# A change to a kernel

A Trainium2 kernel in raw Bass. Each change is traced through the code before it is run; then its result is given, and at the end why.

## The inputs

From the reference program:

~~~python
kernel_name = 'mk_gps_d1_gnn_r8_11a605'
~~~

The reference program's inputs, by name, type and shape:

~~~text
x: float32 [6250, 256]
src: int32 [106250]
dst: int32 [106250]
edge_attr_3: float32 [106250, 3]
L0_gnn_W: float32 [256, 256]
L0_gnn_a_src: float32 [8, 32]
L0_gnn_a_dst: float32 [8, 32]
L0_gnn_edge_W: float32 [256, 3]
L0_gnn_edge_b: float32 [256]
L0_gnn_bias: float32 [256]
L0_mix_W_qkv: float32 [256, 768]
L0_mix_b_qkv: float32 [768]
L0_mix_W_out: float32 [256, 256]
L0_mix_b_out: float32 [256]
L0_ffn_Wr: float32 [256, 8]
L0_ffn_br: float32 [8]
L0_ffn_ln_g: float32 [8, 256]
L0_ffn_ln_b: float32 [8, 256]
L0_ffn_W1: float32 [8, 256, 1024]
L0_ffn_b1: float32 [8, 1024]
L0_ffn_W2: float32 [8, 1024, 256]
L0_ffn_b2: float32 [8, 256]
~~~

## The kernel

This version passes the check below. Parts that the changes do not touch are left out, as marked.

~~~python
from contextlib import ExitStack
import numpy as np
import concourse.bass as bass
from concourse import mybir
F32 = mybir.dt.float32
I32 = mybir.dt.int32
BF16 = mybir.dt.bfloat16
ALU = mybir.AluOpType
ACT = mybir.ActivationFunctionType
AX = mybir.AxisListType
P = 128
N = 6250
C = 256
NT = -(-N // P)
NP = NT * P
LAST = N - (NT - 1) * P
HEADS, HD = 8, 32
E = 106250
EG = -(-E // P)
EP = EG * P
ROW = C + 2 * HEADS
REC = 32
CAP = 36
GS = 4
GMAX = CAP // GS
FRONT = 4
SO = 8
DC = 64
X = 8
FH = 1024
FT = 256
# ... lines 32 to 35 left out
class Chain:
    def __init__(self, eng, sem, per=0):
        self.eng, self.sem, self.per, self.base, self.k = eng, sem, per, 0, 0
    def tile(self, t):
        self.base, self.k = t * self.per, 0
    def end(self):
        assert self.k == self.per, self.k
    def step(self, ins):
        ins.then_inc(self.sem, 1)
        self.k += 1
    def wait(self):
        self.eng.wait_ge(self.sem, self.base + self.k)
    def run(self, ins):
        self.step(ins)
        self.wait()
def after(eng, sem, value):
    if not isinstance(value, int) or value > 0:
        eng.wait_ge(sem, value)
def gate(eng, sem, value, passed):
    after(eng, sem, value)
    eng.sem_inc(passed, 1)
# ... lines 57 to 61 left out
def steps(eng, n, step, ring=2):
# ... lines 63 to 70 left out
def bc(ap, axis, n):
    shape = list(ap.shape)
    shape.insert(axis, n)
    return ap.unsqueeze(axis).to_broadcast(shape)
def at_tile(buf, t):
    return buf[:, bass.ds(t, 1), :].rearrange("p a c -> p (a c)")
# ... lines 77 to 83 stand in the diff
    v.wait_ge(mm, 1)
    ch.run(v.tensor_copy(tot, total[:, 0:c]))
    if pad is not None:
        pad(tot)
    ch.run(v.tensor_tensor_scan(off, ones[:, 0:c], tot, 0.0, ALU.mult, ALU.add))
# ... lines 89 to 102 stand in the diff
    ys = nc.dram_tensor("ys", [FMAX * FT, C], F32).ap()
    with ExitStack() as top:
        def sb(name, shape, dt=F32, ctx=top):
            return ctx.enter_context(nc.sbuf_tensor(name, shape, dt))
        def sem(name, ctx=top):
            return ctx.enter_context(nc.semaphore(name))
        def recycled(names, ctx):
            made = [nc.alloc_semaphore(name=name) for name in names]
            def clear():
                nc.clear_and_free_semaphores(made)
                nc.all_engine_barrier()
            ctx.callback(clear)
            return made
        psum = top.enter_context(nc.psum_tensor("psum", [P, 8 * 512], F32))
        bank = [psum[:, 512 * i:512 * i + 512] for i in range(8)]
        ident = sb("ident", [P, P])
        tri = sb("tri", [P, P])
        ones = sb("ones", [P, P])
        iota = sb("iota", [P, P])
        eps = sb("eps", [P, 1])
# ... lines 123 to 129 stand in the diff
        over = sb("over", [P, 1], I32)
        mask = sb("mask", [P, NT, CAP])
        ew = sb("ew", [P, 4, C], BF16)
# ... lines 133 to 136 left out
        passed = sem("passed")
        with ExitStack() as ph:
# ... lines 139 to 152 left out
            cen = sb("cen", [P, 6], ctx=ph)
            erow = sb("erow", [P, C], ctx=ph)
            esel = sb("esel", [P, 3], ctx=ph)
# ... lines 156 to 191 stand in the diff
                                         (bvc[:], bv_in), (wout[:], wout_in.rearrange(rows, p=P)), (bout[:], bout_in),
                                         (gbias[:], gbias_in), (whs[:, :, 0:C], whT_in.rearrange(rows, p=P)),
# ... lines 194 to 225 stand in the diff
                                          start=(o == 0), stop=(o == 1), skip_group_check=True)
                        for o in range(2):
                            pe.matmul(bank[1][:, 0:C], bvrep[:, o, :], wout[:, o, :], start=(o == 0), stop=(o == 1),
                                      skip_group_check=True)
                        for ic in range(2):
                            for o in range(2):
# ... lines 232 to 272 stand in the diff
                        ch.run(v.tensor_scalar(cen[:], cen[:], -1.0 / C, None, ALU.mult))
                        for o in range(2):
                            for a in range(2):
                                ch.step(v.tensor_scalar(wqk[:, o, a, :], wqk[:, o, a, :], cen[:, 2 * o + a:2 * o + a + 1], None, ALU.add))
                            ch.step(v.tensor_scalar(bqk[:, o, :], bqk[:, o, :], cen[:, 4 + o:5 + o], None, ALU.add))
# ... lines 278 to 283 stand in the diff
                        ch.run(v.tensor_copy(epart[:, 2, :], erest[:]))
                        ch.run(v.tensor_scalar(erest[:], epart[:, 0, :], esel[:, 0:1], None, ALU.mult))
# ... lines 286 to 290 left out
                        v.wait_ge(prep_mm, 1)
                        ch.step(v.tensor_copy(wmo[:].rearrange("p o c -> p (o c)"), bank[0][:]))
                        ch.step(v.tensor_copy(whs[:, :, C:ROW], bank[2][:, 0:32].rearrange("p (o c) -> p o c", o=2)))
# ... lines 294 to 335 stand in the diff
                        gi = info[:, :, 0]
                        ch.run(v.tensor_scalar(slots, dmax[:], float(GS + 1), float(CAP), ALU.max, ALU.min))
                        ch.run(v.tensor_scalar(groups, slots, float(GS - 1), None, ALU.add))
# ... lines 339 to 368 left out
                        slot = bc(iota[:, 0:CAP], 1, NT)
                        past = onehot[:, 0:NT * CAP].rearrange("p (t s) -> p t s", t=NT)
                        ch.step(v.tensor_tensor(mask[:], slot, bc(lead, 2, CAP), ALU.is_lt))
# ... lines 372 to 424 stand in the diff
                tab = sb("tab", [P, 2, ROW], ctx=nd)
                qk = sb("qk", [P, 2, 2, C], ctx=nd)
# ... lines 427 to 437 left out
                c_ln, c_post, c_act, c_end = (sem(s, nd) for s in ("c_ln", "c_post", "c_act", "c_end"))
                ld_x, x_ready, var_ready, sd_ready, xn_ready, xt_mm, xt_ready, q_mm, h_mm, m_mm = (
                    sem(s, nd) for s in ("ld_x", "x_ready", "var_ready", "sd_ready", "xn_ready", "xt_mm",
                                         "xt_ready", "q_mm", "h_mm", "m_mm"))
                qk_ready, k2_ready, q4_ready, k2n_ready, k4_ready, g_mm, q2n_ready, m_added = (
                    sem(s, nd) for s in ("qk_ready", "k2_ready", "q4_ready", "k2n_ready", "k4_ready", "g_mm",
                                         "q2n_ready", "m_added"))
                tab_ready, zero_ready, ss_ready, rs_ready, gt_ready, kv_mm = (
                    sem(s, nd) for s in ("tab_ready", "zero_ready", "ss_ready", "rs_ready", "gt_ready", "kv_mm"))
                st_zero = sem("st_zero", nd)
                st_tab = [sem(f"st_tab{i}", nd) for i in range(2)]
                st_q = [sem(f"st_q{i}", nd) for i in range(2)]
                XT, QP, HP, MP, GP, CP = bank[0], bank[1], bank[2], bank[3], bank[4], bank[5]
                with nc.Block() as block:
                    @block.sync
                    def _(sp):
                        v3 = x[0:(NT - 1) * P, :].rearrange("(t p) c -> p t c", p=P)
                        for a in range(4):
                            sp.dma_start(xm[:, 12 * a:12 * a + 12, :], v3[:, 12 * a:12 * a + 12, :]).then_inc(ld_x, 16)
                        sp.wait_ge(x_ready, 1)
                        sp.dma_start(xm[0:LAST, NT - 1, :], x[(NT - 1) * P:N, :]).then_inc(ld_x, 16)
                        sp.wait_ge(zero_ready, 1)
                        sp.dma_start(xs.rearrange("(r p) c -> p r c", p=P), bc(zero[:, 0:C], 1, (FMAX + 2) * FT // P)).then_inc(st_zero, 16)
                        sp.dma_start(ys.rearrange("(r p) c -> p r c", p=P), bc(zero[:, 0:C], 1, FMAX * FT // P)).then_inc(st_zero, 16)
                        def store(t, b):
                            after(sp, tab_ready, t + 1)
                            sp.dma_start(table[bass.ds(t * P, P), :], tab[:, b, :]).then_inc(st_tab[b], 16)
                            after(sp, q2n_ready, t + 1)
                            sp.dma_start(q2d[bass.ds(t * P, P), :], q2r[:, b, :]).then_inc(st_q[b], 16)
# ... lines 467 to 473 left out
                    def _(pe):
# ... lines 475 to 477 left out
                        def project(t, b):
                            after(pe, xn_ready, t + 1)
                            after(pe, xt_ready, t)
                            for o in range(2):
                                mm = pe.transpose(XT[:, P * o:P * o + P], xn[:, b, P * o:P * o + P], ident[:])
                            mm.then_inc(xt_mm, 1)
                            for ps, w, width, free, done in (
# ... lines 485 to 489 left out
                                for o in range(2):
                                    mm = pe.matmul(ps[:, 0:width], xT[:, b, P * o:P * o + P], w[:, o, :],
                                                   start=(o == 0), stop=(o == 1))
                                mm.then_inc(done, 1)
                        def sums(t, b, n):
                            after(pe, k2n_ready, t + 1)
                            after(pe, k4_ready, t + 1)
                            for o in range(2):
# ... lines 498 to 501 left out
                                mm = pe.matmul(CP[:, 2 + o:3 + o], k4[0:n, b, P * o:P * o + P], ones[0:n, 0:1],
                                               start=False, stop=False, skip_group_check=True)
                            mm.then_inc(g_mm, 1)
                        def step(t, b):
                            if not (isinstance(t, int) and t == NT):
                                project(t, b)
                            if not (isinstance(t, int) and t == 0):
                                sums(t - 1, 1 - b, LAST if isinstance(t, int) and t == NT else P)
                        steps(pe, NT + 1, step)
                        pe.wait_ge(gt_ready, 1)
                        for cb in range(2):
                            for o in range(2):
                                mm = pe.matmul(XT[:, C * cb:C * cb + C], gts[:, o, P * cb:P * cb + P], wmo[:, o, :],
# ... lines 515 to 517 left out
                    def _(act):
                        def first(t, b):
# ... lines 520 to 536 left out
                        def step(t, b):
                            if not (isinstance(t, int) and t == NT):
                                first(t, b)
                            if not (isinstance(t, int) and t == 0):
                                squares(t - 1, 1 - b)
# ... lines 542 to 589 left out
                        def step(t, b):
                            if not (isinstance(t, int) and t == NT):
                                first(t, b)
                            if not (isinstance(t, int) and t == 0):
                                second(t - 1, 1 - b)
# ... lines 595 to 609 left out
        with ExitStack() as ed:
# ... lines 611 to 628 left out
            with ExitStack() as eb:
# ... lines 630 to 639 left out
                RT = [bank[4].bitcast(BF16), bank[5].bitcast(BF16)]
                AC = [bank[6], bank[7]]
# ... lines 642 to 653 left out
                    def _(sp):
                        def store(t, b):
                            after(sp, oo_ready, t + 1)
                            sp.dma_start(aggs[bass.ds(t * P, P), :], oo[:, b, :]).then_inc(st_oo[b], 16)
                        steps(sp, NT, store)
                        sp.wait_ge(st_oo[0], 16 * 25)
                        sp.wait_ge(st_oo[1], 16 * 24)
# ... lines 661 to 874 left out
                    def _(sp):
                        def tile(t, j):
                            sp.dma_start(oo[:, 0, :], aggs[bass.ds(t * P, P), :]).then_inc(ld_row, 16)
                            after(sp, row_done, j + 1)
                            sp.dma_start(aggs[bass.ds(t * P, P), :], oo[:, 1, :]).then_inc(st_row, 16)
                            after(sp, st_row, 16 * j + 16)
                            sp.sem_inc(passed, 1)
                        over_tiles(sp, tile)
# ... lines 883 to 916 left out
                    def _(act):
                        def chunk(q):
                            after(act, turned, q + 1)
                            act.copy(recT[:, 0, 0:SG, :].rearrange("p k e -> p (k e)"), RT[0][:, 0:SG * P]).then_inc(rec_ready, 1)
                            after(act, al_ready, q + 1)
                            act.activation(pr[:, 0, 0:(SO + 1) * HEADS], al[:, 0, 0:(SO + 1) * HEADS], ACT.Exp).then_inc(exp_ready, 1)
                        over_tiles(act, lambda t, j: over_chunks(act, t, chunk))
# ... lines 924 to 992 left out
        with ExitStack() as ro:
# ... lines 994 to 1008 left out
            both = sb("both", [P, X * NT], ctx=ro)
# ... lines 1010 to 1027 left out
            QT, MX, UT, LG = bank[0], bank[1], bank[2], bank[3]
            with nc.Block() as block:
                @block.sync
                def _(sp):
                    sp.dma_start(wr[:], wr_in.rearrange("(o p) c -> p o c", p=P)).then_inc(ld_wr, 16)
                    sp.dma_start(br[:], br_in).then_inc(ld_wr, 16)
                    def load(t, b):
                        after(sp, q_mm, t - 1)
                        sp.dma_start(qrow[:, b, :], q2d[bass.ds(t * P, P), :]).then_inc(ld_q[b], 16)
                    steps(sp, NT, load)
# ... lines 1038 to 1078 left out
                    def step(t, b):
                        if not (isinstance(t, int) and t == NT):
                            mix(t, b)
                        if not (isinstance(t, int) and t == 0):
                            router(t - 1, 1 - b)
# ... lines 1084 to 1089 left out
                def _(act):
                    def first(t, b):
# ... lines 1092 to 1102 left out
                    def step(t, b):
                        if not (isinstance(t, int) and t == NT):
                            first(t, b)
                        if not (isinstance(t, int) and t == 0):
                            second(t - 1, 1 - b)
# ... lines 1108 to 1118 left out
                def _(v):
                    ln = Chain(v, c_ln, 6)
                    def first(t, b):
# ... lines 1122 to 1148 left out
                    def step(t, b):
                        if not (isinstance(t, int) and t == NT):
                            first(t, b)
                        if not (isinstance(t, int) and t == 0):
                            second(t - 1, 1 - b)
# ... lines 1154 to 1157 left out
                    top, tmp = small[:, 1, :], small[:, 2, :]
# ... lines 1159 to 1163 left out
                    v.sem_inc(ex_in, 1)
# ... lines 1165 to 1184 left out
                    v.sem_inc(cnt_ready, 1)
                    def pad(tot):
# ... lines 1187 to 1190 left out
                        ch.run(v.tensor_copy(tot, int_a[:]))
                        ch.run(v.tensor_tensor_scan(small[:, 3, 0:X], ones[:, 0:X], tot, 0.0, ALU.mult, ALU.add))
                        ch.run(v.tensor_copy(xinfo[:, X, 0:1], small[:, 3, X - 1:X]))
# ... lines 1194 to 1200 stand in the diff
                        ch.run(v.tensor_reduce(tmp, over(hot[:]), AX.X, ALU.add))
                        ch.run(v.tensor_copy(xplace[:, :, k], tmp))
                    v.sem_inc(place_ready, 1)
        with ExitStack() as ff:
# ... lines 1205 to 1214 left out
            ld_b, ld_xr, x_mm, xt_ready, h_mm, gelu_done, y_mm, y_out, y_stored, st_y, w_used, y_free, y_rows = (
                sem("f_" + s, ff) for s in ("ld_b", "ld_xr", "x_mm", "xt_ready", "h_mm", "gelu_done", "y_mm", "y_out",
                                            "y_stored", "st_y", "w_used", "y_free", "y_rows"))
            ld_w = [sem(f"f_ld_w{i}", ff) for i in range(2)]
            FM = FH // P
            HB = bank[1:5]
# ... lines 1221 to 1223 left out
            with nc.Block() as block:
                @block.sync
                def _(sp):
                    def rows(i):
                        return xs[bass.ds(i * FT, FT), :].rearrange("(r p) c -> p r c", p=P)
                    sp.sem_inc(y_stored, 1)
                    sp.dma_start(xr[:], rows(0)).then_inc(ld_xr, 16)
                    for dst, src in ((fb1[:], b1_in), (fb2[:].rearrange("p e c -> p (e c)"), b2_in), (lng[:], lng_in),
                                     (lnb[:], lnb_in)):
                        sp.dma_start(dst, src).then_inc(ld_b, 16)
# ... lines 1234 to 1236 left out
                    with sp.Fori(0, n) as i:
# ... lines 1238 to 1240 left out
                        sp.dma_start(ys[bass.ds(i * FT, FT), :].rearrange("(r p) c -> p r c", p=P), yo[:]).then_inc(st_y, 16)
                        after(sp, st_y, (i + 1) * 16)
                        sp.sem_inc(y_stored, 1)
# ... lines 1244 to 1246 left out
                def _(pool):
                    for e in range(X):
                        after(pool, w_used, e - 1)
                        pool.dma_start(fw1[:, e % 2, :, :], w1[e].rearrange("(o p) f -> p o f", p=P)).then_inc(ld_w[e % 2], 16)
                        pool.dma_start(fw2[:, e % 2, :, :], w2[e].rearrange("(m p) c -> p m c", p=P)).then_inc(ld_w[e % 2], 16)
                @block.tensor
                def _(pe):
                    def turn(i):
                        after(pe, ld_xr, (i + 1) * 16)
                        for o in range(2):
                            for r in range(2):
                                mm = pe.transpose(bank[0][:, FT * o + P * r:FT * o + P * r + P], xr[:, r, P * o:P * o + P], ident[:])
                        mm.then_inc(x_mm, 1)
                    turn(0)
                    for e in range(X):
                        n, before = tiles_of(pe, e)
                        pe.wait_ge(ld_w[e % 2], 32 * (e // 2 + 1))
                        with pe.Fori(0, n) as c:
                            i = pe.snap(before + c)
                            after(pe, xt_ready, i + 1)
                            for m in range(FM):
                                after(pe, gelu_done, i * FM + m + 1)
                                for o in range(2):
                                    mm = pe.matmul(HB[m % 4][:, 0:FT], fw1[:, e % 2, o, P * m:P * m + P], xT[:, o, :],
# ... lines 1271 to 1273 left out
                            for r in range(2):
                                if r == 0:
                                    after(pe, y_free, i + 1)
                                for m in range(FM):
                                    if r == 0:
                                        after(pe, gelu_done, i * FM + m + 5)
                                    mm = pe.matmul(bank[5 + r][:, 0:C], hT[:, m, P * r:P * r + P], fw2[:, e % 2, m, :],
# ... lines 1281 to 1284 left out
                def _(act):
                    act.sem_inc(gelu_done, 4)
                    act.wait_ge(ld_b, 64)
                    for e in range(X):
                        n, before = tiles_of(act, e)
                        with act.Fori(0, n) as c:
                            i = act.snap(before + c)
                            for m in range(FM):
                                after(act, h_mm, i * FM + m + 1)
                                act.activation(hT[:, m, :], HB[m % 4][:, 0:FT], ACT.Gelu,
                                               bias=fb1[:, FM * e + m:FM * e + m + 1]).then_inc(gelu_done, 1)
                @block.vector
                def _(v):
# ... lines 1298 to 1335 left out
                def _(pool):
                    def fetch(t, b):
                        after(pool, o_ready, t - R + 1)
                        pool.tensor_copy(cidx[:, b, :], at_tile(xplace, t)).then_inc(c_pool, 1)
                        gate(pool, c_pool, t + 1, passed)
                        for k in range(2):
                            pool.indirect_dma_start(yrow[:, b, k, :], None, ys,
                                                    bass.IndirectOffsetOnAxis(ap=cidx[:, b, k:k + 1], axis=0)).then_inc(ld_y[b], 16)
                    steps(pool, NT, fetch, R)
# ... lines 1345 to 1353 left out
                    def step(t, b):
                        after(v, st_o[b], 4 * (t - b))
                        add(t, b)
                    steps(v, NT, step, R)
                @block.sync
                def _(sp):
                    def store(t, b):
                        after(sp, o_ready, t + 1)
                        if isinstance(t, int) and t == NT - 1:
                            sp.dma_start(out[t * P:N, :], orow[0:LAST, b, :]).then_inc(st_o[b], 16)
                        else:
                            sp.dma_start(out[bass.ds(t * P, P), :], orow[:, b, :]).then_inc(st_o[b], 16)
                    steps(sp, NT, store, R)
                    for b in range(R):
                        sp.wait_ge(st_o[b], 16 * (NT // R + (b < NT % R)))
# ... lines 1369 to 1375 left out
        pad = np.full((EP - E,) + v.shape[1:], fill, v.dtype)
# ... lines 1377 to 1413 left out
~~~

## The check

Each version is built for the chip and then run in the instruction-level simulator with its race detector on. The run must end, and the outputs must be finite and agree with the reference within bounds. A version can fail by a data race, a semaphore race, a deadlock, NaN or inf, wrong values, a read of memory that it has not written, or a refusal by the build. The simulator fills memory that was never written with NaN and refuses most reads of bytes that still belong to an earlier tile.

## Change 1, to the kernel above

~~~diff
--- before.py
+++ after.py
@@ -77,7 +77,7 @@
 def places(v, ch, mm, onehot, scan, small, below, total, ones, classes, pad):
     c = classes
     cnt, tot, off, row = small[:, 0, 0:c], small[:, 4, 0:c], small[:, 5, 0:c], small[:, 6, 0:c]
-    ch.run(v.tensor_tensor_scan(scan[:], ones[:, 0:1].to_broadcast([P, onehot.shape[1]]), onehot[:], 0.0,
+    ch.run(v.tensor_tensor_scan(scan, ones[:, 0:1].to_broadcast([P, onehot.shape[1]]), onehot, 0.0,
                                 ALU.mult, ALU.add))
     ch.run(v.tensor_tensor_scan(row, ones[:, 0:c], cnt, 0.0, ALU.mult, ALU.add))
     ch.run(v.tensor_tensor(row, row, cnt, ALU.subtract))
@@ -89,14 +89,13 @@
     ch.run(v.tensor_tensor(off, off, tot, ALU.subtract))
     ch.run(v.tensor_tensor(off, off, row, ALU.subtract))
     ch.run(v.scalar_tensor_tensor(out=off, in0=below[:, 0:c], scalar=-1.0, in1=off, op0=ALU.add, op1=ALU.add))
-    s3 = scan[:].rearrange("p (c t) -> p c t", c=c)
+    s3 = scan.rearrange("p (c t) -> p c t", c=c)
     ch.run(v.tensor_tensor(s3, s3, bc(off, 2, onehot.shape[1] // c), ALU.add))
 def gps_kernel(nc, x, dst_i, src_i, attr, wqk_in, bqk_in, wvT_in, bv_in, wout_in, bout_in, gbias_in, whT_in,
                wh_in, asd_in, erow_in, wr_in, br_in, lng_in, lnb_in, w1, b1_in, w2, b2_in,
                ident_in, tri_in, sel_in, iota_in, node_in, out):
     table = nc.dram_tensor("table", [NP, ROW], F32).ap()
     recs = nc.dram_tensor("recs", [EP + FRONT, REC], BF16).ap()
-    meta = nc.dram_tensor("meta", [NP, 4], I32).ap()
     q2d = nc.dram_tensor("q2d", [NP, C], F32).ap()
     aggs = nc.dram_tensor("aggs", [NP, C], F32).ap()
     xs = nc.dram_tensor("xs", [(FMAX + 2) * FT, C], F32).ap()
@@ -123,7 +122,7 @@
         xm = sb("xm", [P, NT, C])
         kvo = sb("kvo", [P, 2, C])
         degs = sb("degs", [P, NT])
-        metas = sb("metas", [P, NT, 4], I32)
+        metas = sb("metas", [P, NT, 2], I32)
         place_i = sb("place_i", [P, NT], I32)
         fetch = sb("fetch", [P, NT + 1, 2], I32)
         info = sb("info", [P, NT, 6], I32)
@@ -156,36 +155,61 @@
             epart = sb("epart", [P, 3, C], BF16, ctx=ph)
             erest = sb("erest", [P, C], ctx=ph)
             with ExitStack() as hs:
-                zero_bf = sb("zero_bf", [P, 512], BF16, ctx=hs)
-                iota_bf = sb("iota_bf", [P, P], BF16, ctx=hs)
-                dsti = sb("dsti", [P, EG], I32, ctx=hs)
-                part_i = sb("part_i", [P, EG], I32, ctx=hs)
-                dlo = sb("dlo", [P, EG], ctx=hs)
-                dhi = sb("dhi", [P, EG], ctx=hs)
-                oh_lo = sb("oh_lo", [P, 3, P], BF16, ctx=hs)
-                oh_hi = sb("oh_hi", [P, 3, NT], BF16, ctx=hs)
+                BL = EG // 3
+                RG = EG // 3
+                part = xm[:].rearrange("p t c -> p (t c)")
+                FIT = NT * C // BL
+                rows_a = part.bitcast(I32)[:, 0:FIT * BL].rearrange("p (t s) -> p t s", t=FIT)
+                rows_b = sb("rows_b", [P, NT - FIT, BL], I32, ctx=hs)
+                def node_row(t):
+                    return rows_a[:, t, :] if t < FIT else rows_b[:, t - FIT, :]
+                onehot = part[:, 0:DC * NT]
+                scan = part[:, DC * NT:2 * DC * NT]
+                bndi = sb("bndi", [P, 3], I32, ctx=hs)
+                bndf = sb("bndf", [P, 3], ctx=hs)
+                diag = sb("diag", [P, 3, P], ctx=hs)
+                bnd = sb("bnd", [P, 3 * P], ctx=hs)
+                below = sb("below", [P, 3 * P], ctx=hs)
+                nodes = sb("nodes", [P, NT], I32, ctx=hs)
+                nodef = sb("nodef", [P, NT], ctx=hs)
+                shift = sb("shift", [P, P], ctx=hs)
+                wrap = sb("wrap", [P, P], ctx=hs)
+                wcol = sb("wcol", [P, 2], ctx=hs)
+                blk = sb("blk", [P, NT], ctx=hs)
+                blki = sb("blki", [P, NT], I32, ctx=hs)
+                fine = sb("fine", [P, NT], ctx=hs)
+                first = sb("first", [P, NT + 1], ctx=hs)
                 deg = sb("deg", [P, NT], ctx=hs)
                 small = sb("small", [P, 8, DC], ctx=hs)
-                nodes = sb("nodes", [P, NT], I32, ctx=hs)
-                msrc = sb("msrc", [P, NT, 5], I32, ctx=hs)
-                mstage = sb("mstage", [P, 4, 5], I32, ctx=hs)
+                posi = sb("posi", [P, NT], I32, ctx=hs)
+                poslo = sb("poslo", [P, NT], ctx=hs)
+                poshi = sb("poshi", [P, NT], ctx=hs)
+                hot_hi = sb("hot_hi", [P, NT, NT], ctx=hs)
+                vals = sb("vals", [P, NT, 3, NT], ctx=hs)
                 dmax = sb("dmax", [P, NT], ctx=hs)
-                onehot = sb("onehot", [P, DC * NT], ctx=hs)
-                scan = sb("scan", [P, DC * NT], ctx=hs)
-                (ld_const, ld_w, ld_edge, dve_c, pe_c, act_c, pool_c, prep_ready, prep_mm, oh_lo_ready, oh_hi_ready, oh_used,
-                 hist_done, iota_ready, hi_ready, deg_ready, deg_mm, cnt_ready, cnt_mm, msrc_ready, degs_ready, dmax_ready,
-                 meta_in) = recycled(
-                    ("ld_const", "ld_w", "ld_edge", "t_dve", "t_pe", "t_act", "t_pool", "prep_ready", "prep_mm", "oh_lo_ready",
-                     "oh_hi_ready", "oh_used", "hist_done", "iota_ready", "hi_ready", "deg_ready", "deg_mm", "cnt_ready",
-                     "cnt_mm", "msrc_ready", "degs_ready", "dmax_ready", "meta_in"), hs)
-                st_meta = recycled([f"st_meta{i}" for i in range(4)], hs)
+                att = sb("att", [P, EG, 3], ctx=hs)
+                srci = sb("srci", [P, EG], I32, ctx=hs)
+                rest = sb("rest", [P, RG, 3], ctx=hs)
+                rec = sb("rec", [P, RG, REC], BF16, ctx=hs)
+                hot_lo = part[:, 0:NT * P].rearrange("p (t e) -> p t e", t=NT)
+                recs_v = recs[FRONT:FRONT + EP, :].rearrange("(p g) c -> p g c", p=P)
+                (ld_const, ld_bnd, ld_w, ld_att, dve_c, act_c, bnd_ready, bnd_mm, blk_ready, prep_ready, prep_mm,
+                 rec_split, rec_copied, st_rec, st_front) = recycled(
+                    ("ld_const", "ld_bnd", "ld_w", "ld_att", "t_dve", "t_act", "bnd_ready", "bnd_mm", "blk_ready",
+                     "prep_ready", "prep_mm", "rec_split", "rec_copied", "st_rec", "st_front"), hs)
+                (first_ready, next_mm, cnt_ready, cnt_mm, vals_ready, hot_ready, meta_mm, degs_ready, dmax_ready) = recycled(
+                    ("first_ready", "next_mm", "cnt_ready", "cnt_mm", "vals_ready", "hot_ready", "meta_mm",
+                     "degs_ready", "dmax_ready"), hs)
+                NC = 7
+                ld_rows = recycled([f"ld_rows{i}" for i in range(NC)], hs)
                 with nc.Block() as block:
                     @block.sync
                     def _(sp):
-                        for dst, src in ((ident, ident_in), (tri, tri_in), (iota, iota_in), (esel, sel_in),
-                                         (nodes, node_in)):
+                        sp.dma_start(bndi[:], dst_i.rearrange("p (k s) -> p k s", s=BL)[:, :, 0]).then_inc(ld_bnd, 16)
+                        for dst, src in ((nodes, node_in), (ident, ident_in), (tri, tri_in), (iota, iota_in), (esel, sel_in)):
                             sp.dma_start(dst[:], src).then_inc(ld_const, 16)
-                        sp.dma_start(dsti[:], dst_i).then_inc(ld_edge, 16)
+                        sp.dma_start(att[:], attr).then_inc(ld_att, 16)
+                        sp.dma_start(srci[:], src_i).then_inc(ld_att, 16)
                         rows = "(o p) c -> p o c"
                         for dst, src in ((wqk[:].rearrange("p o a c -> p o (a c)"), wqk_in.rearrange(rows, p=P)),
                                          (bqk[:].rearrange("p a c -> p (a c)"), bqk_in), (wvT[:], wvT_in.rearrange(rows, p=P)),
@@ -194,32 +218,28 @@
                                          (wh[:], wh_in.rearrange(rows, p=P)), (asd[:], asd_in.rearrange(rows, p=P)),
                                          (erow[:], erow_in)):
                             sp.dma_start(dst, src).then_inc(ld_w, 16)
-                        for j in range(4):
-                            sp.wait_ge(st_meta[j], 16 * (NT // 4 + (j < NT % 4)))
-                        sp.dma_start(metas[:], meta.rearrange("(t p) c -> p t c", p=P)).then_inc(meta_in, 16)
+                        for k in range(3):
+                            sp.wait_ge(rec_copied, k + 1)
+                            if k == 0:
+                                sp.dma_start(recs[0:FRONT, :], rec[0:FRONT, 0, :]).then_inc(st_front, 16)
+                            sp.dma_start(recs_v[:, RG * k:RG * k + RG, :], rec[:]).then_inc(st_rec, 16)
+                        sp.wait_ge(st_rec, 48)
                     @block.gpsimd
                     def _(pool):
-                        pool.wait_ge(msrc_ready, 1)
-                        def place(t, j, n):
-                            if n is not None:
-                                gate(pool, st_meta[j], n, passed)
-                            pool.tensor_copy(mstage[:, j, :], msrc[:, bass.ds(t, 1), :].rearrange("p a c -> p (a c)")).then_inc(pool_c, 1)
-                            gate(pool, pool_c, t + 1, passed)
-                            pool.indirect_dma_start(meta, bass.IndirectOffsetOnAxis(ap=mstage[:, j, 4:5], axis=0),
-                                                    mstage[:, j, 0:4], None).then_inc(st_meta[j], 16)
-                        for j in range(4):
-                            place(j, j, None)
-                        with pool.Fori(1, NT // 4) as i:
-                            for j in range(4):
-                                place(4 * i + j, j, 16 * i)
-                        for j in range(NT % 4):
-                            place(NT - NT % 4 + j, j, 16 * (NT // 4))
+                        blocks = dst_i.rearrange("p (k s) -> (p k) s", s=BL)
+                        for t in range(NT):
+                            if t % NC == 0:
+                                pool.wait_ge(blk_ready, t // NC + 1)
+                            pool.indirect_dma_start(node_row(t), None, blocks,
+                                                    bass.IndirectOffsetOnAxis(ap=blki[:, t:t + 1], axis=0)).then_inc(ld_rows[t // NC], 16)
                         pool.wait_ge(degs_ready, 1)
                         pool.partition_all_reduce(dmax[:], degs[:], P, bass.bass_isa.ReduceOp.max).then_inc(dmax_ready, 1)
                     @block.tensor
                     def _(pe):
+                        pe.wait_ge(bnd_ready, 1)
+                        pe.matmul(bank[3][:, 0:3 * P], ones[:], diag[:].rearrange("p k e -> p (k e)"), start=True,
+                                  stop=True).then_inc(bnd_mm, 1)
                         pe.wait_ge(prep_ready, 1)
-                        pe.wait_ge(ld_w, 16 * 11)
                         for ic in range(2):
                             for o in range(2):
                                 pe.matmul(bank[0][:, C * ic:C * ic + C], wvT[:, o, P * ic:P * ic + P], wout[:, o, :],
@@ -232,41 +252,59 @@
                                 mm = pe.matmul(bank[2][:, 16 * ic:16 * ic + 16], wh[:, o, P * ic:P * ic + P], asd[:, o, :],
                                                start=(o == 0), stop=(o == 1), skip_group_check=True)
                         mm.then_inc(prep_mm, 1)
-                        pe.matmul(bank[3][:, 0:NT], zero_bf[:, 0:P], zero_bf[:, 0:NT], start=True, stop=False,
-                                  skip_group_check=True)
-                        with pe.Fori(0, EG // 3) as i:
-                            for j in range(3):
-                                g = 3 * i + j
-                                pe.wait_ge(oh_hi_ready, g + 1)
-                                pe.wait_ge(oh_lo_ready, g + 1)
-                                pe.matmul(bank[3][:, 0:NT], oh_lo[:, j, :], oh_hi[:, j, :], start=False, stop=False,
-                                          skip_group_check=True).then_inc(oh_used, 1)
-                        pe.matmul(bank[3][:, 0:NT], zero_bf[:, 0:P], zero_bf[:, 0:NT], start=False, stop=True,
-                                  skip_group_check=True).then_inc(hist_done, 1)
-                        pe.wait_ge(deg_ready, 1)
-                        pe.matmul(bank[4][:, 0:NT], tri[:], deg[:], start=True, stop=True)
-                        pe.matmul(bank[5][:, 0:NT], ones[:], deg[:], start=True, stop=True).then_inc(deg_mm, 1)
+                        pe.wait_ge(first_ready, 1)
+                        pe.matmul(bank[4][:, 0:NT], shift[:], first[:, 0:NT], start=True, stop=False)
+                        pe.matmul(bank[4][:, 0:NT], wrap[:], first[:, 1:NT + 1], start=False, stop=True).then_inc(next_mm, 1)
                         pe.wait_ge(cnt_ready, 1)
                         pe.matmul(bank[6][:, 0:DC], tri[:], small[:, 0, :], start=True, stop=True)
                         pe.matmul(bank[7][:, 0:DC], ones[:], small[:, 0, :], start=True, stop=True).then_inc(cnt_mm, 1)
+                        pe.wait_ge(vals_ready, 1)
+                        for t in range(NT):
+                            if t % NC == 0:
+                                pe.wait_ge(hot_ready, t // NC + 1)
+                            mm = pe.matmul(bank[5][:, 0:3 * NT], hot_lo[:, t, :], vals[:, t, :, :].rearrange("p a e -> p (a e)"),
+                                           start=(t == 0), stop=(t == NT - 1))
+                        mm.then_inc(meta_mm, 1)
+                    @block.scalar
+                    def _(act):
+                        ch = Chain(act, act_c)
+                        for k in range(3):
+                            act.wait_ge(rec_split, 2 * k + 1)
+                            for j in (1, 2):
+                                ch.run(act.copy(rec[:, :, 9 * j:9 * j + 9], rec[:, :, 0:9]))
+                            act.wait_ge(rec_split, 2 * k + 2)
+                            act.sem_inc(rec_copied, 1)
                     @block.vector
                     def _(v):
                         ch = Chain(v, dve_c)
-                        v.sem_inc(oh_used, 3)
                         ch.step(v.memset(ones[:], 1.0))
                         ch.step(v.memset(eps[:], LN_EPS))
-                        ch.step(v.memset(zero_bf[:], 0.0))
-                        ch.run(v.memset(ew[:], 0.0))
+                        ch.run(v.memset(first[:], float(E)))
                         v.wait_ge(ld_const, 16 * 5)
+                        v.wait_ge(ld_bnd, 16)
+                        ch.step(v.tensor_copy(nodef[:], nodes[:]))
+                        ch.run(v.tensor_copy(bndf[:], bndi[:]))
+                        for k in range(3):
+                            ch.step(v.tensor_scalar(diag[:, k, :], ident[:], bndf[:, k:k + 1], None, ALU.mult))
                         ch.step(v.tensor_copy(ident_bf[:], ident[:]))
-                        ch.run(v.tensor_copy(iota_bf[:], iota[:]))
-                        v.sem_inc(iota_ready, 1)
-                        v.wait_ge(ld_edge, 16)
-                        ch.run(v.tensor_scalar(part_i[:], dsti[:], 7, None, ALU.logical_shift_right))
-                        ch.run(v.tensor_copy(dhi[:], part_i[:]))
-                        v.sem_inc(hi_ready, 1)
-                        ch.run(v.tensor_scalar(part_i[:], dsti[:], 127, None, ALU.bitwise_and))
-                        ch.run(v.tensor_copy(dlo[:], part_i[:]))
+                        ch.step(v.tensor_scalar(wcol[:, 0:1], nodef[:, 0:1], -1.0, None, ALU.add))
+                        ch.run(v.tensor_scalar(wcol[:, 1:2], nodef[:, 0:1], 0.0, float(P + 4), ALU.is_equal, ALU.mult))
+                        v.sem_inc(bnd_ready, 1)
+                        ch.step(v.tensor_scalar(shift[:], iota[:], wcol[:, 0:1], None, ALU.is_equal))
+                        ch.run(v.tensor_scalar(wcol[:, 1:2], wcol[:, 1:2], -5.0, None, ALU.add))
+                        ch.step(v.tensor_scalar(wrap[:], iota[:], wcol[:, 1:2], None, ALU.is_equal))
+                        v.wait_ge(bnd_mm, 1)
+                        ch.run(v.tensor_copy(bnd[:], bank[3][:, 0:3 * P]))
+                        for c in range(NT // NC):
+                            ts = slice(NC * c, NC * c + NC)
+                            for t in range(NC * c, NC * c + NC):
+                                ch.step(v.tensor_scalar(below[:], bnd[:], nodef[:, t:t + 1], None, ALU.is_lt, ALU.add,
+                                                        accum_out=blk[:, t:t + 1]))
+                            ch.wait()
+                            ch.run(v.tensor_scalar(blk[:, ts], blk[:, ts], -1.0, 0.0, ALU.add, ALU.max))
+                            ch.run(v.tensor_copy(blki[:, ts], blk[:, ts]))
+                            v.sem_inc(blk_ready, 1)
+                        ch.step(v.memset(ew[:], 0.0))
                         v.wait_ge(ld_w, 16 * 11)
                         ch.step(v.tensor_reduce(cen[:, 0:4], wqk[:].rearrange("p o a c -> p (o a) c"), AX.X, ALU.add))
                         ch.run(v.tensor_reduce(cen[:, 4:6], bqk[:], AX.X, ALU.add))
@@ -278,6 +316,22 @@
                             ch.step(v.tensor_scalar(bvrep[:, o, :], ones[:], bvc[:, o:o + 1], None, ALU.mult))
                         ch.run(v.tensor_copy(epart[:, 0, :], erow[:]))
                         v.sem_inc(prep_ready, 1)
+                        def records(k):
+                            g = slice(RG * k, RG * k + RG)
+                            if k:
+                                v.wait_ge(st_rec, 16 * k)
+                                v.wait_ge(st_front, 16)
+                            ch.run(v.tensor_copy(rec[:, :, 0:3], att[:, g, :]))
+                            ch.run(v.tensor_tensor(rest[:], att[:, g, :], rec[:, :, 0:3], ALU.subtract))
+                            ch.run(v.tensor_copy(rec[:, :, 3:6], rest[:]))
+                            ch.run(v.tensor_tensor(rest[:], rest[:], rec[:, :, 3:6], ALU.subtract))
+                            ch.run(v.tensor_copy(rec[:, :, 6:9], rest[:]))
+                            v.sem_inc(rec_split, 1)
+                            ch.step(v.memset(rec[:, :, 27:30], 1.0))
+                            ch.run(v.tensor_copy(rec[:].bitcast(I32)[:, :, REC // 2 - 1], srci[:, g]))
+                            v.sem_inc(rec_split, 1)
+                        v.wait_ge(ld_att, 32)
+                        records(0)
                         ch.run(v.tensor_tensor(erest[:], erow[:], epart[:, 0, :], ALU.subtract))
                         ch.run(v.tensor_copy(epart[:, 1, :], erest[:]))
                         ch.run(v.tensor_tensor(erest[:], erest[:], epart[:, 1, :], ALU.subtract))
@@ -294,42 +348,48 @@
                         ch.run(v.tensor_copy(bvo[:], bank[1][:, 0:C]))
                         ch.run(v.tensor_tensor(bmo[:], bvo[:], bout[:], ALU.add))
                         ch.run(v.tensor_tensor(bmo[:], bmo[:], gbias[:], ALU.add))
-                        k0 = ch.k
-                        with v.Fori(0, EG // 3) as i:
-                            for j in range(3):
-                                g = 3 * i + j
-                                v.wait_ge(oh_used, g + 1)
-                                v.tensor_scalar(oh_hi[:, j, :], iota_bf[:, 0:NT], dhi[:, bass.ds(g, 1)], None,
-                                                ALU.is_equal).then_inc(oh_hi_ready, 1)
-                                v.tensor_scalar(oh_lo[:, j, :], iota_bf[:], dlo[:, bass.ds(g, 1)], None,
-                                                ALU.is_equal).then_inc(oh_lo_ready, 1)
-                        v.wait_ge(hist_done, 1)
-                        ch.run(v.tensor_copy(deg[:], bank[3][:, 0:NT]))
-                        v.sem_inc(deg_ready, 1)
-                        cls, ptr, tmp = small[:, 1, 0:NT], small[:, 2, 0:NT], small[:, 3, 0:NT]
+                        records(1)
+                        records(2)
+                        for t in range(NT):
+                            if t % NC == 0:
+                                v.wait_ge(ld_rows[t // NC], 16 * NC)
+                            ch.step(v.tensor_scalar(rest[:].rearrange("p g c -> p (g c)")[:, 0:BL], node_row(t), nodef[:, t:t + 1],
+                                                    None, ALU.is_lt, ALU.add, accum_out=fine[:, t:t + 1]))
+                        ch.wait()
+                        ch.run(v.scalar_tensor_tensor(out=first[:, 0:NT], in0=blk[:], scalar=float(BL), in1=fine[:],
+                                                      op0=ALU.mult, op1=ALU.add))
+                        v.sem_inc(first_ready, 1)
+                        v.wait_ge(next_mm, 1)
+                        ch.run(v.tensor_tensor(deg[:], bank[4][:, 0:NT], first[:, 0:NT], ALU.subtract))
+                        cls = small[:, 1, 0:NT]
                         ch.run(v.tensor_scalar(cls, deg[:], float(DC - 1), None, ALU.min))
-                        oh3 = onehot[:].rearrange("p (c t) -> p c t", c=DC)
+                        oh3 = onehot.rearrange("p (c t) -> p c t", c=DC)
                         ch.run(v.tensor_tensor(oh3, bc(iota[:, 0:DC], 2, NT), bc(cls, 1, DC), ALU.is_equal))
                         ch.run(v.tensor_reduce(small[:, 0, :], oh3, AX.X, ALU.add))
                         v.sem_inc(cnt_ready, 1)
-                        v.wait_ge(deg_mm, 1)
-                        ch.run(v.tensor_tensor_scan(tmp, ones[:, 0:NT], bank[5][:, 0:NT], 0.0, ALU.mult, ALU.add))
-                        ch.run(v.tensor_tensor(tmp, tmp, bank[5][:, 0:NT], ALU.subtract))
-                        ch.run(v.tensor_tensor(ptr, tmp, bank[4][:, 0:NT], ALU.add))
                         pos = small[:, 7, 0:NT]
                         places(v, ch, cnt_mm, onehot, scan, small, bank[6], bank[7], ones, DC, None)
-                        ch.run(v.tensor_tensor(scan[:], scan[:], onehot[:], ALU.mult))
-                        ch.run(v.tensor_reduce(pos, scan[:].rearrange("p (c t) -> p t c", c=DC), AX.X, ALU.add))
-                        ch.step(v.tensor_copy(msrc[:, :, 0], nodes[:]))
-                        ch.step(v.tensor_copy(msrc[:, :, 1], ptr))
-                        ch.step(v.tensor_copy(msrc[:, :, 2], deg[:]))
-                        ch.step(v.memset(msrc[:, :, 3], 0))
-                        ch.step(v.tensor_copy(msrc[:, :, 4], pos))
+                        ch.run(v.tensor_tensor(scan, scan, onehot, ALU.mult))
+                        ch.run(v.tensor_reduce(pos, scan.rearrange("p (c t) -> p t c", c=DC), AX.X, ALU.add))
                         ch.run(v.tensor_copy(place_i[:], pos))
-                        v.sem_inc(msrc_ready, 1)
-                        v.wait_ge(meta_in, 16)
-                        ch.run(v.tensor_copy(degs[:], metas[:, :, 2]))
+                        ch.step(v.tensor_scalar(posi[:], place_i[:], 127, None, ALU.bitwise_and))
+                        ch.run(v.tensor_scalar(blki[:], place_i[:], 7, None, ALU.logical_shift_right))
+                        ch.step(v.tensor_copy(poslo[:], posi[:]))
+                        ch.run(v.tensor_copy(poshi[:], blki[:]))
+                        ch.run(v.tensor_tensor(hot_hi[:], bc(iota[:, 0:NT], 1, NT), bc(poshi[:], 2, NT), ALU.is_equal))
+                        for j, what in enumerate((nodef[:], first[:, 0:NT], deg[:])):
+                            ch.step(v.tensor_tensor(vals[:, :, j, :], hot_hi[:], bc(what, 2, NT), ALU.mult))
+                        ch.wait()
+                        v.sem_inc(vals_ready, 1)
+                        for c in range(NT // NC):
+                            ts = slice(NC * c, NC * c + NC)
+                            ch.run(v.tensor_tensor(hot_lo[:, ts, :], bc(iota[:], 1, NC), bc(poslo[:, ts], 2, P), ALU.is_equal))
+                            v.sem_inc(hot_ready, 1)
+                        v.wait_ge(meta_mm, 1)
+                        ch.run(v.tensor_copy(degs[:], bank[5][:, 2 * NT:3 * NT]))
                         v.sem_inc(degs_ready, 1)
+                        ch.run(v.tensor_copy(metas[:].rearrange("p t c -> p c t"),
+                                             bank[5][:, 0:2 * NT].rearrange("p (c t) -> p c t", c=2)))
                         v.wait_ge(dmax_ready, 1)
                         slots, groups, lead, run = (small[:, i, 0:NT] for i in (0, 1, 2, 3))
                         upto = small[:, 4, 0:NT]
@@ -372,53 +432,6 @@
                         ch.run(v.tensor_tensor(past, slot, bc(upto, 2, CAP), ALU.is_ge))
                         ch.run(v.tensor_tensor(mask[:], mask[:], past, ALU.max))
                         ch.run(v.tensor_scalar(mask[:], mask[:], MASK, None, ALU.mult))
-            with ExitStack() as rc:
-                RG = EG // 3
-                att = sb("att", [P, EG, 3], ctx=rc)
-                srci = sb("srci", [P, EG], I32, ctx=rc)
-                rest = sb("rest", [P, RG, 3], ctx=rc)
-                rec = sb("rec", [P, RG, REC], BF16, ctx=rc)
-                ld_att, rec_split, rec_copied, st_rec, st_front, r_dve, r_act = (
-                    sem(s, rc) for s in ("ld_att", "rec_split", "rec_copied", "st_rec", "st_front", "r_dve", "r_act"))
-                recs_v = recs[FRONT:FRONT + EP, :].rearrange("(p g) c -> p g c", p=P)
-                with nc.Block() as block:
-                    @block.sync
-                    def _(sp):
-                        sp.dma_start(att[:], attr).then_inc(ld_att, 16)
-                        sp.dma_start(srci[:], src_i).then_inc(ld_att, 16)
-                        for k in range(3):
-                            sp.wait_ge(rec_copied, k + 1)
-                            if k == 0:
-                                sp.dma_start(recs[0:FRONT, :], rec[0:FRONT, 0, :]).then_inc(st_front, 16)
-                            sp.dma_start(recs_v[:, RG * k:RG * k + RG, :], rec[:]).then_inc(st_rec, 16)
-                        sp.wait_ge(st_rec, 48)
-                    @block.vector
-                    def _(v):
-                        ch = Chain(v, r_dve)
-                        v.wait_ge(ld_att, 32)
-                        for k in range(3):
-                            g = slice(RG * k, RG * k + RG)
-                            if k:
-                                v.wait_ge(st_rec, 16 * k)
-                                v.wait_ge(st_front, 16)
-                            ch.run(v.tensor_copy(rec[:, :, 0:3], att[:, g, :]))
-                            ch.run(v.tensor_tensor(rest[:], att[:, g, :], rec[:, :, 0:3], ALU.subtract))
-                            ch.run(v.tensor_copy(rec[:, :, 3:6], rest[:]))
-                            ch.run(v.tensor_tensor(rest[:], rest[:], rec[:, :, 3:6], ALU.subtract))
-                            ch.run(v.tensor_copy(rec[:, :, 6:9], rest[:]))
-                            v.sem_inc(rec_split, 1)
-                            ch.step(v.memset(rec[:, :, 27:30], 1.0))
-                            ch.run(v.tensor_copy(rec[:].bitcast(I32)[:, :, REC // 2 - 1], srci[:, g]))
-                            v.sem_inc(rec_split, 1)
-                    @block.scalar
-                    def _(act):
-                        ch = Chain(act, r_act)
-                        for k in range(3):
-                            act.wait_ge(rec_split, 2 * k + 1)
-                            for j in (1, 2):
-                                ch.run(act.copy(rec[:, :, 9 * j:9 * j + 9], rec[:, :, 0:9]))
-                            act.wait_ge(rec_split, 2 * k + 2)
-                            act.sem_inc(rec_copied, 1)
             with ExitStack() as nd:
                 xn = sb("xn", [P, 2, C], ctx=nd)
                 xT = sb("xT", [P, 2, C], ctx=nd)
@@ -1194,7 +1207,7 @@
                         ch.run(v.tensor_tensor(small[:, 3, 0:X], small[:, 3, 0:X], tot, ALU.subtract))
                         ch.run(v.tensor_copy(xinfo[:, 0:X, 1], small[:, 3, 0:X]))
                         ch.run(v.tensor_scalar(tot, tot, float(FT), None, ALU.mult))
-                    places(v, ch, cnt_mm, both, scan, small, bank[4], bank[5], ones, X, pad)
+                    places(v, ch, cnt_mm, both[:], scan[:], small, bank[4], bank[5], ones, X, pad)
                     s3 = scan[:].rearrange("p (c t) -> p c t", c=X)
                     for k, hot in enumerate((hot1, hot2)):
                         ch.run(v.tensor_tensor(hot[:], hot[:], s3, ALU.mult))
~~~

### Trace

1. The hunks in order.
 - `places`: `scan` and `onehot` now arrive as access patterns; `both[:]`, `scan[:]` at the router call.
 - `meta` DRAM tensor dropped; `metas` narrows from 4 to 2 columns.
 - hs allocations: histogram buffers go; `part` views `xm`; `rows_a`, `rows_b`, `diag`, `bnd`, `below`, `shift`, `wrap`, `first`, `hot_hi`, `vals`, `hot_lo`, record buffers and new recycled semaphores come.
 - sync: `bndi`, `att`, `srci` loads and record stores; `metas` load removed.
 - gpsimd: the metadata scatter becomes 49 gathers.
 - tensor: bank 3 broadcast, bank 4 shift, bank 5 placement; `ld_w` wait removed.
 - scalar: record copies. vector: block search, degrees, one-hot placement. The old rc block is deleted.

2. Constants. NT = 49, EG = 831, BL = RG = 277, FIT = 12544 // 277 = 45. `rows_a` takes 45*277 = 12465 of the 12544 words of `xm`; `rows_b` holds tiles 45 to 48. `onehot` is words 0:3136, `scan` 3136:6272, `hot_lo` 0:6272. With NC = 7, 49 tiles make exactly 7 chunks.

3. `places`. `onehot.shape[1]` is 3136 = 64*49, and `scan.rearrange("p (c t) -> p c t", c=c)` works on a pattern. The router passes `both[:]` of width 392 = 8*49. The later `onehot[:, 0:NT * CAP]` takes 1764 words. Closed.

4. Boundaries. `bndi` gets the first word of each of 384 blocks. `diag[:, k, :]` is `ident` times column k; `ones` against it gives every partition all 384 starts in `bank[3][:, 0:3 * P]`, 1536 bytes of a 2 KiB bank. Is `diag` ready? The steps are followed by the `ch.run` writing `wcol[:, 1:2]`, whose cumulative wait covers them, before `v.sem_inc(bnd_ready, 1)`. `bnd` is read only after its own `ch.run`. Closed.

5. Block search. `blk` counts starts below the node; minus 1, clamped at 0, it names the block. With no start below, block 0 contributes 0 and the first edge is 0. With 3 below, block 2 contributes 2*277 plus its count. With all 384 below, the block is 383, the last of the gather's 384 rows. This needs destinations sorted in `(p g)` order; the old running pointer into `recs`, stored as `(p g)`, needed the same edge order. The host packing and padding value are left out. A padding value above all nodes gives first = 106250 for padding nodes, matching `memset(first[:], float(E))`.

6. Do the repeated scratch writes race? Seven consecutive `ch.step(v.tensor_scalar(below[:], ...))` write `below` without a wait, and 49 write the same 277 words of `rest`. Nothing reads either result in these loops. The Trainium skill on VectorE describes a pipeline flush after every op, and warns of a stale read after a write on the same engine. It does not grant a completion signal. The true outputs `blk[:, t:t+1]` and `fine[:, t:t+1]` are distinct columns, and `ch.wait()` precedes their reads. No data consumer is harmed; whether the detector objects to unread overlapping writes remains an open risk.

7. Gathers. Pool waits `blk_ready` for 1 at t = 0, 2 at t = 7, 7 at t = 42; each increment follows the `ch.run` that writes that chunk of `blki`. Each `ld_rows[c]` receives 7*16 = 112, and Vector waits for exactly `16 * NC` = 112, so completion order among the seven does not matter. Destinations are disjoint. The later overwrite of `blki` follows all seven waits. The row width 277 matches the destination, and each partition has one index.

8. First and degree. The second scan reads int32 rows against `nodef` and writes fp32, with counts at most 277. `first` is at most 106368, exact in fp32. `shift[p,m]` is 1 at m = p-1, so bank 4 row 0 holds first of node 1. For row 127, `wcol` is 132-5 = 127 on partition 0 and -5 elsewhere, so `wrap` picks `first[0, t+1]`; at t = 48 that is column 49, holding E. The two matmuls form one start/stop group. `wcol[:, 1:2]` is waited for before `wrap` reads it, and `first_ready` follows cumulative waits.

9. Sharing `xm`. At `oh3`, all row scans have completed through `ch.wait()` and the following runs. `hot_lo` covers `onehot` and `scan`, whose last read is the `ch.run` reduction into `pos`. PE waits `hot_ready` at t = 0, 7, ..., 42, and later chunks lie in other words. `past` overwrites this area only after `v.wait_ge(meta_mm, 1)`. The node phase reloads `xm` in a later block. Closed.

10. Placement. `poslo` is position & 127, `poshi` is position >> 7. Bank 5 accumulates 147 columns over 49 matmuls. For position 300, low 44 and high 2, partition 44 column 2 receives the node, column 51 first, column 100 degree. That matches the old `(t p)` layout. Every position occurs once if placement is a permutation, as the old scatter used it. `degs` takes 98:147; `metas` takes 0:98 permuted, converting whole numbers to int32. Its visible users after this are left out, so the unused status of the dropped two columns cannot be read here. Vector reads one PSUM tensor in each copy.

11. Removed waits. PE no longer waits `ld_w`. Vector waits 16*11, then increments `prep_ready`; PE waits for that before reading `wvT`, `wout`, `wh` and `asd`. The chain is intact. The old `oh_used`, `hist_done`, `deg_mm` and `meta_in` users leave with their blocks in the printed code.

12. Records. `records(0)` raises `rec_split` to 1 and 2; Scalar waits for 1, copies to 9:18 and 18:27, waits for 2, then increments `rec_copied`. Vector concurrently writes only columns 27:32, so all 32 columns are filled. For k = 1, reuse waits `st_rec` 16 and `st_front` 16; for k = 2, 32. SP's order never waits, ahead of a store, for work behind that same store. `rest` is next used by the row scans after `records(2)` has completed its runs. `prep_ready` precedes `records(0)`, so no cycle forms.

13. Space. `vals` is 28812 bytes, `hot_hi` 9604, the record group 34348; `onehot` and `scan` save 25088. The other phase allocations are left out, so no total can be formed.

14. Forecast. No ordering or arithmetic fault is established. The leading risk is the detector treating the unwaited writes of `below` and `rest` as a race, followed by unseen space and host padding. The riskiest new access is the gather into `xm`; `v.wait_ge(ld_rows[t // NC], 16 * NC)` closes it before use and reuse. Passing is the likelier result.

Verdict before the run: it passes the check (chance of passing: 75 in 100).

### Result

The version was refused by the build.

~~~text
ValueError: Your last dimension for in_dst ap.ap=[[277, 384]] isn't contiguous! This results in O(n) DMAs for 1 element each. Fix or silence with `dma_start(..., allow_slow_non_contiguous=True)` or `with nc.allow_non_contiguous_dma(reason=...)`, which add [1, 1] padding
  line 1425, in kernel: gps_kernel(nc, *args, out)
  line 206, in gps_kernel: @block.sync
  line 208, in _: sp.dma_start(bndi[:], dst_i.rearrange("p (k s) -> p k s", s=BL)[:, :, 0]).then_inc(ld_bnd, 16)
~~~

## Trying a fix

The message rejects the `bndi` load in `sync`. Its pattern `[[277, 384]]` is the DRAM side: `dst_i` has rows of EG = 831 = 3 * 277 words, and `[:, :, 0]` keeps one word per block. The partition step 831 equals three block steps, so 128 * 3 starts merge into 384 elements at step 277, each moved alone. The change set this off by replacing the whole-row load of `dst_i` with that slice. A repair can move contiguous runs, pass `allow_slow_non_contiguous=True` or use `nc.allow_non_contiguous_dma(reason=...)`, and must still give `bndf` three starts per partition. Loading whole rows and letting Vector pick the columns does so. The first 831 words of `part` can hold them: the gathers write there only after `blk_ready`, which follows the copy into `bndf`. The other printed DMAs in the change keep contiguous last dimensions.

~~~diff
--- before.py
+++ after.py
@@ -166,5 +166,5 @@
                 onehot = part[:, 0:DC * NT]
                 scan = part[:, DC * NT:2 * DC * NT]
-                bndi = sb("bndi", [P, 3], I32, ctx=hs)
+                bndi = part.bitcast(I32)[:, 0:EG]
                 bndf = sb("bndf", [P, 3], ctx=hs)
                 diag = sb("diag", [P, 3, P], ctx=hs)
@@ -206,5 +206,5 @@
                     @block.sync
                     def _(sp):
-                        sp.dma_start(bndi[:], dst_i.rearrange("p (k s) -> p k s", s=BL)[:, :, 0]).then_inc(ld_bnd, 16)
+                        sp.dma_start(bndi, dst_i).then_inc(ld_bnd, 16)
                         for dst, src in ((nodes, node_in), (ident, ident_in), (tri, tri_in), (iota, iota_in), (esel, sel_in)):
                             sp.dma_start(dst[:], src).then_inc(ld_const, 16)
@@ -284,5 +284,5 @@
                         v.wait_ge(ld_bnd, 16)
                         ch.step(v.tensor_copy(nodef[:], nodes[:]))
-                        ch.run(v.tensor_copy(bndf[:], bndi[:]))
+                        ch.run(v.tensor_copy(bndf[:], bndi.rearrange("p (k s) -> p k s", s=BL)[:, :, 0]))
                         for k in range(3):
                             ch.step(v.tensor_scalar(diag[:, k, :], ident[:], bndf[:, k:k + 1], None, ALU.mult))
~~~

The load becomes whole rows of 831 contiguous words, and the strided pick moves to Vector. No space is added. Reuse of the words by the first three gathers is ordered: `ld_bnd`, the waited copy, `blk_ready`, then Pool. What the early refusal may still hide is the repeated unwaited writing of `below` and `rest`, which the detector may report, the space total, or the left-out host packing. These keep the chance moderate. Chance of passing: 62 in 100.

The patched version failed with a data race.

~~~text
RaceCondition: Single-core race (core 0)
WRITE(below) without proper synchronization with prior op WRITE(below) which is DVE instruction #16, but this WRITE is only synchronized with DVE instructions through #15.
Prior Instruction I-364 : DVE TensorScalarPtr wait:S[t_dve]>=15 out=[dt.float32@below_set:[[384, 128], [1, 384]], dt.float32@blk_set:[[49, 128], [1, 1]]] in=[dt.float32@bnd_set:[[384, 128], [1, 384]], dt.float32@nodef_set:[[49, 128], [1, 1]]] op0=AluOpType.is_lt reverse0=False op1=AluOpType.add reverse1=False apply_transpose=False is_tensor_scalar_addr=False is_scalar_tensor_tensor=False is_tensor_tensor_scan=False negate_second_output=False  update:S[t_dve]++1
[cut]
~~~

### A second try, on top of the first

The run shows the first fault gone: the build ended, and a race it hid now shows. Step 6 left this risk open. The printed part of the message, which is cut at its end, names two writes of `below`. Vector takes 15 counted steps through the copy into `bnd`; instruction #16, waiting for `S[t_dve]>=15`, is the search's first write. The next `ch.step` rewrites the same 384 words with no wait for count 16, so it is ordered only through #15. The change's block search set this off. Nobody reads `below`, but the two writes still need an order. The 49 row scans repeat the slip on `rest`. Making both `ch.run` orders every write; separate scratch per scan would also do but needs space.

~~~diff
--- before.py
+++ after.py
@@ -299,5 +299,5 @@
                             ts = slice(NC * c, NC * c + NC)
                             for t in range(NC * c, NC * c + NC):
-                                ch.step(v.tensor_scalar(below[:], bnd[:], nodef[:, t:t + 1], None, ALU.is_lt, ALU.add,
+                                ch.run(v.tensor_scalar(below[:], bnd[:], nodef[:, t:t + 1], None, ALU.is_lt, ALU.add,
                                                         accum_out=blk[:, t:t + 1]))
                             ch.wait()
@@ -354,5 +354,5 @@
                             if t % NC == 0:
                                 v.wait_ge(ld_rows[t // NC], 16 * NC)
-                            ch.step(v.tensor_scalar(rest[:].rearrange("p g c -> p (g c)")[:, 0:BL], node_row(t), nodef[:, t:t + 1],
+                            ch.run(v.tensor_scalar(rest[:].rearrange("p g c -> p (g c)")[:, 0:BL], node_row(t), nodef[:, t:t + 1],
                                                     None, ALU.is_lt, ALU.add, accum_out=fine[:, t:t + 1]))
                         ch.wait()
~~~

Each scan now waits for its own count before the next rewrites `below` or `rest`, so both loops are ordered. The step counts do not change, because `run` is `step` plus a wait, and no other engine waits on `dve_c` in the printed lines. The build has shown that the space suffices. What remains is a later fault the race hid, in the gathers, the placement or the host's padding, none of which has run to its end. Chance of passing: 76 in 100.

The patched version passed the check.

The pass confirms that whole-row staging satisfies the builder and that waiting per scan satisfies the detector; the patched version was not run on a chip. The patch cures both. It gives up the narrow boundary load and issuing scans without waits. The two loop hunks were not tested separately, so the one for `rest` is not proven alone. A few rotating scratch slots, with a wait before each is rewritten, would be another place to mend.

## Why change 1 failed

The deciding rule comes from the message: in a raw Bass kernel such as this one, the builder refuses a DMA with a non-contiguous last dimension unless the call, or a surrounding `nc.allow_non_contiguous_dma`, allows it. The Trainium skill's DMA page gives the cost: one descriptor per element. Before the change, `sp.dma_start(dsti[:], dst_i)` loaded whole rows.

The second rule is the detector's: a write over an earlier write needs an order, though both come from Vector and nobody reads the bytes. Before the change, the slots `oh_lo` and `oh_hi` were rewritten only after `oh_used`.

On a chip. The build refuses this version, so no program exists and nothing reaches a chip.

The trace in hindsight. Step 4 went wrong. It said "`bndi` gets the first word of each of 384 blocks" and went straight to the values and to "Closed", assuming that the source pattern was acceptable to `dma_start`. Writing the source as step and count would have raised the question.

Step 6 left the repeated writes of `below` and `rest` as an open risk. The run after the first try bore that out for `below`; no report for `rest` is shown, and the patched version waits in both loops. Step 14 ranked that race first but never listed the legality of the new DMA, and so wrongly called passing the likelier result.

To carry over. When a change to a raw Bass kernel adds a DMA that picks one element per block, write each side's pattern as steps and counts: if the last step is larger than 1 and neither the call nor a surrounding context allows it, this builder refuses the kernel. When a loop on Vector rewrites one scratch buffer, order each write after the last, even where nobody reads it.
